# A change to a kernel

A Trainium2 kernel in raw Bass. Each change is traced through the code before it is run; then its result is given, and at the end why.

## The inputs

From the reference program:

~~~python
kernel_name = 'mk_decoder_postln_d4_seqx_r8_6f4fea'
~~~

The reference program's inputs, by name, type and shape:

~~~text
x: float32 [16, 128, 256]
ctx_2048: float32 [16, 128, 256]
mask_BxSxS2_ff0: float32 [16, 128, 128]
L0_attn_Wq: float32 [256, 2048]
L0_attn_Wk: float32 [256, 2048]
L0_attn_Wv: float32 [256, 2048]
L0_attn_Wa: float32 [256, 16]
L0_attn_ba: float32 [16]
L0_attn_Wb: float32 [256, 16]
L0_attn_bb: float32 [16]
L0_attn_Wg: float32 [256, 2048]
L0_attn_Wo: float32 [2048, 256]
L0_attn_qconv_w: float32 [2048, 1, 4]
L0_attn_qconv_b: float32 [2048]
L0_attn_kconv_w: float32 [2048, 1, 4]
L0_attn_kconv_b: float32 [2048]
L0_attn_vconv_w: float32 [2048, 1, 4]
L0_attn_vconv_b: float32 [2048]
L0_attn_ln_g: float32 [128]
L0_attn_ln_b: float32 [128]
L0_xattn_Wq: float32 [256, 256]
L0_xattn_bq: float32 [256]
L0_xattn_Wk: float32 [256, 256]
L0_xattn_bk: float32 [256]
L0_xattn_Wv: float32 [256, 256]
L0_xattn_bv: float32 [256]
L0_ffn_ln_gamma: float32 [256]
L0_ffn_ln_beta: float32 [256]
L0_ffn_spline_bases: float32 [64, 4, 16]
L0_ffn_spline_slopes: float32 [64, 4, 16]
L0_ffn_output_scale: float32 [64]
L1_attn_W_Q: float32 [16, 256, 16]
L1_attn_W_K: float32 [16, 256, 16]
L1_attn_W_V: float32 [16, 256, 16]
L1_attn_W_G: float32 [256, 256]
L1_attn_W_O: float32 [256, 256]
L1_attn_gn_weight: float32 [256]
L1_attn_gn_bias: float32 [256]
L1_xattn_wq: float32 [256, 256]
L1_xattn_bq: float32 [256]
L1_xattn_wkv: float32 [512, 256]
L1_xattn_bkv: float32 [512]
L1_xattn_wp: float32 [256, 256]
L1_xattn_bp: float32 [256]
L1_ffn_wq_gate: int32 [704, 256]
L1_ffn_s_gate: float32 [704]
L1_ffn_wq_up: int32 [704, 256]
L1_ffn_s_up: float32 [704]
L1_ffn_wq_down: int32 [256, 704]
L1_ffn_s_down: float32 [256]
L2_attn_w_q_down: float32 [192, 256]
L2_attn_q_norm_w: float32 [192]
L2_attn_w_q_up: float32 [3072, 192]
L2_attn_w_kv_down: float32 [128, 256]
L2_attn_kv_norm_w: float32 [64]
L2_attn_w_kv_up: float32 [4096, 64]
L2_attn_w_o: float32 [256, 2048]
L2_ffn_W_g: float32 [1024, 256]
L2_ffn_W_u: float32 [1024, 256]
L2_ffn_W_d: float32 [256, 1024]
L3_attn_W_in: float32 [8512, 256]
L3_attn_conv_w: float32 [4352, 1, 4]
L3_attn_conv_b: float32 [4352]
L3_attn_dt_bias: float32 [64]
L3_attn_A_log: float32 [64]
L3_attn_D_param: float32 [64]
L3_attn_norm_w: float32 [4096]
L3_attn_W_out: float32 [256, 4096]
L3_xattn_gamma: float32 []
L3_ffn_W1: float32 [1024, 256]
L3_ffn_B1: float32 [1024]
L3_ffn_W2: float32 [256, 1024]
L3_ffn_B2: float32 [256]
~~~

## The kernel

This version passes the check below. Parts that the changes do not touch are left out, as marked.

~~~python
from contextlib import ExitStack
import numpy as np
import concourse.bass as bass
from concourse import mybir
F32 = mybir.dt.float32
BF16 = mybir.dt.bfloat16
I32 = mybir.dt.int32
ALU = mybir.AluOpType
ACT = mybir.ActivationFunctionType
AX = mybir.AxisListType
NB = 16
T = 128
D = 256
TOK = NB * T
# ... lines 15 to 18 left out
        self.sem, self.base, self.total, self.seen = sem, base, total, 0
    def at(self, n):
        assert 0 < n <= self.total, (n, self.total)
        return self.sem, self.base + n
# ... lines 23 to 28 left out
        self.sem, self.n = sem, 0
# ... lines 30 to 33 left out
def bc(ap, n, inner=False):
    if inner:
        return ap.unsqueeze(2).broadcast_to([ap.shape[0], ap.shape[1], n])
    return ap.unsqueeze(1).broadcast_to([ap.shape[0], n, ap.shape[1]])
def g4(ap):
    return ap.rearrange("p (b t) -> p b t", b=4)
def blk(j, n=128):
    return slice(n * j, n * j + n)
# ... lines 42 to 48 left out
        self.ident = self.at("ident", [128, 128], F32)
        self.identb = self.at("identb", [128, 128], BF16)
        self.negf = self.at("negf", [128, 128], F32)
        self.neg = self.at("neg", [128, 128], BF16)
        self.tril = self.at("trilT", [128, 128], F32)
        self.ones = self.at("ones", [128, 128], F32)
        self.R = self.at("R", [128, 4, D], F32)
        self.st = self.at("st", [128, 4, 12], F32)
        self.rsq = self.at("rsq", [128, 16], F32)
        self.free0 = self.low
        self.ps = ctx.enter_context(nc.psum_tensor("ps", [128, 8, 512], F32))
        sem = lambda name: ctx.enter_context(nc.semaphore(name))
# ... lines 61 to 66 left out
        self.own = {e: sem("own_" + e) for e in ("scalar", "vector", "gpsimd")}
        self.room = {}
    def at(self, name, shape, dt, off=None):
        size = int(np.prod(shape[1:])) * (2 if dt == BF16 else 4)
        size = -(-size // 32) * 32
        if off is None:
            if self.low < self.hole[1] and self.low + size > self.hole[0]:
                self.low = self.hole[1]
            off, self.low = self.low, self.low + size
        self.names += 1
        assert off + size <= 229360, (name, off + size)
        return self.nc.alloc_sbuf_tensor_at(f"{name}_{self.names}", list(shape), dt, offset=off)
# ... lines 79 to 84 left out
        sem, base = spare.pop(0) if spare else (self.ctx.enter_context(self.nc.semaphore(f"{engine}_{name}")), 0)
        return Signal(sem, base, total)
    def hand_on(self, stage):
        for engine, signals in stage.signals.items():
            self.spare.setdefault(engine, []).extend((s.sem, s.base + s.total) for s in signals)
    def bank(self, n):
        return self.ps[:, n, :]
# ... lines 92 to 137 left out
    def rsqrt(self, dve, own, x, eps, w, scale=None):
# ... lines 139 to 156 left out
        for j, (row, ready) in enumerate(rows):
# ... lines 158 to 165 left out
    def norm_vector(self, dve, own, n, g, sums, R=None):
        R = R or self.R
# ... lines 168 to 178 left out
        self.c, self.n, self.signals, self.prev, core.newest = core, n, {}, core.newest, self
        self.ins, self.ps = core.ins, core.ps
        core.low, core.hole = core.free0 + self.PLACE, (0, 0)
# ... lines 182 to 202 left out
        for to, of in pairs:
# ... lines 204 to 215 left out
class Delta(Stage):
# ... lines 217 to 223 left out
        self.wv, self.wg, self.wo = c.sets(6, "dwv", 2, 128), c.sets(6, "dwg", 2, 128), c.sets(6, "dwo", D)
        self.id32 = c.f32("did", 32, 32)
        at, self.first, self.batch = 0, [], []
# ... lines 227 to 232 left out
    def load(self, sp):
        c, i = self.c, self.ins
        cols = lambda n, h: i[f"L0_attn_W{n}"].rearrange("(c p) n -> p c n", p=128)[:, :, blk(h)]
# ... lines 236 to 243 left out
        for t in range(-4, self.U + self.LAG):
# ... lines 245 to 261 left out
            if 0 <= n < self.U:
# ... lines 263 to 266 left out
                for k in range(4):
                    to = self.Nd[m % 2, n - self.first[m], :, k, :, :].rearrange("b s t -> s b t")
# ... lines 269 to 287 left out
    def blocks_in(self, sp, v):
# ... lines 289 to 291 left out
        for k in range(4):
            of = self.TTd[m % 2, v - self.first[m], :, k, :, :].rearrange("b c t -> c b t")
            sp.dma_start(g4(self.TT[v % 4][blk(k, 32), :])[:, :, blk(k, 32)], of).then_inc(self.t_sem[v % 4], 16)
        for k in range(3):
            of = self.Td[m % 2, v - self.first[m], :, k, :, :].rearrange("b t c -> t b c")
# ... lines 297 to 299 left out
        self.col = c.f32("dcol", NB, 3, 16)
        self.hl, self.one = c.f32("dhl", 2), c.f32("done", 128)
        self.S3 = c.at("dS3", [96, TOK], BF16)
        self.sel = c.at("dsel", [96, 16], BF16)
# ... lines 304 to 309 left out
        self.KQ, self.E, self.V, self.W = c.sets(2, "dKQ", 4, 2, 128), c.sets(2, "dE", 4, 132), c.sets(2, "dV", 512), c.sets(2, "dW", 512)
        self.G, self.O, self.L, self.GO = c.sets(2, "dG", 512), c.sets(2, "dO", 512), c.f32("dL", 512), c.f32("dGO", 512)
        self.TT, self.T, self.X = c.sets(4, "dTT", 512), c.sets(4, "dT", 4, 64), c.sets(2, "dX", 4, 64)
# ... lines 313 to 315 left out
        self.A, self.B1, self.cum, self.Bt = over("dA", 13, F32), over("dB1", 13, F32, 2048), over("dcum", 12, F32), over("dBt", 12, F32, 2048)
        self.hi, self.mid, self.lo = (over("d" + n, 11, BF16, 1024 * k) for k, n in enumerate(("hi", "mid", "lo")))
        t, s, v, p = ((lambda name, n, e=e: self.sig(e, name, n)) for e in ("tensor", "scalar", "vector", "gpsimd"))
        self.ab_mm, self.ab_tr = t("ab", 1), t("ab_turned", 1)
        self.abs_, self.beta, self.soft = s("abs", 1), s("beta", 1), s("softplus", 1)
        self.cummed, self.cols, self.split, self.ready = v("cum", 1), v("cols", 1), v("split", 4), v("ready", 1)
        self.blank = p("blank", 1)
        self.kp, self.qp, self.vp, self.gp, self.eb = t("k", U), t("q", U), t("v", U), t("gate", U), t("decay", U)
        self.sc, self.vt, self.x32, self.y32, self.x64, self.y64 = t("score", 2 * U), t("v_turned", U), t("x32", U), t("y32", U), t("x64", U), t("y64", U)
# ... lines 325 to 327 left out
        self.wc, self.os, self.gt, self.ex = s("w", U), s("o", U), s("gate", U), s("exp", U)
        self.dk, self.dq, self.dv, self.sk, self.sq, self.sv = v("k", U), v("q", U), v("v", U), v("k_silu", U), v("q_silu", U), v("v_silu", U)
        self.nr, self.on, self.go, self.summed = v("scores", 2 * U), v("o", U), v("gated", U), v("summed", 4)
# ... lines 331 to 340 left out
    def tensor(self, pe):
        c, bank, room = self.c, self.c.bank, self.c.room
# ... lines 343 to 359 left out
        room[2] = room[3] = self.cummed.at(1)
        room[4] = room[5] = self.cols.at(1)
        pe.wait_ge(*self.blank.at(1))
        for step, u, r, g, h in self.order():
# ... lines 364 to 391 left out
            elif step == "x32":
                pe.wait_ge(*room[7])
                pe.wait_ge(self.dma[11 + u % 4], 112 * (u // 4 + 1))
                for b in range(4):
                    for k in range(2):
                        lo, hi = blk(2 * k, 32), blk(2 * k + 1, 32)
# ... lines 398 to 400 left out
            elif step == "y32":
                pe.wait_ge(*self.xc32.at(u + 1))
                TT = g4(self.TT[u % 4][:, :])
                for b in range(4):
                    for k in range(2):
                        lo, hi = blk(2 * k, 32), blk(2 * k + 1, 32)
                        pe.matmul(bank(7)[lo, 128 + 32 * b:160 + 32 * b], self.X[s][hi, b, 0:32], TT[hi, b, hi], start=True, stop=True,
                                  tile_position=(64 * k + 32, 64 * k))
                    lo, hi = blk(0, 32), blk(1, 32)
                    t = pe.matmul(bank(7)[hi, 256 + 32 * b:288 + 32 * b], TT[hi, b, hi], self.X[s][hi, b, 0:32], start=True, stop=True,
                                  tile_position=(32, 32))
                t.then_inc(*self.y32.up)
            elif step == "x64":
                pe.wait_ge(*self.yc32.at(u + 1))
                lo, hi = blk(0, 64), blk(1, 64)
# ... lines 416 to 418 left out
            elif step == "y64":
                pe.wait_ge(*self.xc64.at(u + 1))
                lo, hi, TT = blk(0, 64), blk(1, 64), g4(self.TT[u % 4][:, :])
# ... lines 422 to 468 left out
    def scalar(self, act, own):
        c, bank, small = self.c, self.c.bank, self.small
# ... lines 471 to 480 left out
        for step, u, r, g, h in self.order():
# ... lines 482 to 523 left out
            elif step == "y32":
                act.wait_ge(*self.y32.at(u + 1))
                TT, p = g4(self.TT[u % 4][:, :]), bank(7).rearrange("p (i b n) -> p i b n", i=4, b=4)
                for k in range(2):
                    lo, hi = blk(2 * k, 32), blk(2 * k + 1, 32)
# ... lines 529 to 554 left out
    def vector(self, dve, own):
        c, bank, col, small = self.c, self.c.bank, self.col, self.small
        C1 = 128.0 ** -0.5 / 2
        def then(ins):
            dve.wait_ge(own.sem, own(ins))
# ... lines 560 to 585 left out
        to = lambda n: col[:, :, n, :].rearrange("p (g j) h -> p g j h", j=4)
# ... lines 587 to 592 left out
        def taps(p, acc, k, done):
            acc, p = g4(acc[:, :]), g4(p)
# ... lines 595 to 602 left out
        for step, u, r, g, h in self.order():
# ... lines 604 to 668 left out
    def gpsimd(self, pool, own):
        def then(ins):
            pool.wait_ge(own.sem, own(ins))
# ... lines 672 to 678 left out
        for m, n in enumerate(self.BATCHES):
# ... lines 680 to 685 left out
            for s in range(1, 31):
                part = tmp[:, 0:(31 - s) * s].rearrange("p (t c) -> p t c", c=s)
# ... lines 688 to 704 left out
        self.S, self.P, self.PT, self.m = c.sets(2, "aS", 4, T), c.sets(2, "aP", 4, T), c.sets(2, "aPT", 512), c.sets(2, "am", 12)
        t, s, v = ((lambda name, n, e=e: self.sig(e, name, n)) for e in ("tensor", "scalar", "vector"))
        self.qk, self.vp, self.sc, self.pt, self.o = t("qk", 16), t("v", 8), t("s", 4), t("pt", 4), t("o", 4)
        self.qkc, self.ex, self.ptc = s("qk", 16), s("exp", 4), s("pt", 4)
# ... lines 709 to 715 left out
        c, bank, room = self.c, self.c.bank, self.c.room
        pe.wait_ge(self.dma[0], 64)
        for step, g, s in self.order():
# ... lines 719 to 759 left out
        c, bank = self.c, self.c.bank
        self.before(act)
        act.wait_ge(self.dma[0], 64)
        for step, g, s in self.order():
# ... lines 764 to 783 left out
        c, bank = self.c, self.c.bank
        self.before(dve)
        dve.wait_ge(self.dma[0], 64)
        for step, g, s in self.order():
# ... lines 788 to 808 left out
class Spline(Stage):
# ... lines 810 to 834 left out
        self.sums, self.xg, self.one, self.tabs, self.ranged = v("sums", 1), v("xg", 4), v("onehot", 4), v("tab", 1), v("range", 8)
# ... lines 836 to 847 left out
        c, bank, room = self.c, self.c.bank, self.c.room
        self.before(pe)
        for step, g, s in self.order():
# ... lines 851 to 876 left out
        c, bank = self.c, self.c.bank
# ... lines 878 to 880 left out
        for step, g, s in self.order():
# ... lines 882 to 894 left out
    def vector(self, dve, own):
        c, bank, run, BIG = self.c, self.c.bank, self.run, self.BIG
# ... lines 897 to 901 left out
        def then(ins):
            dve.wait_ge(own.sem, own(ins))
        for step, g, s in self.order():
# ... lines 905 to 947 left out
            elif step in ("look", "close"):
# ... lines 949 to 952 left out
                mn, mx, sc = (GT[:, :, n:n + 1].rearrange("p b n -> p (b n)") for n in (129, 130, 128))
# ... lines 954 to 988 left out
        for step, g, s in self.order():
# ... lines 990 to 1008 left out
        self.head, self.rp, self.dm = c.f32("rhead", 8), c.f32("rrp", 2, T), c.f32("rdm", 16, T)
# ... lines 1010 to 1025 left out
        self.pj, self.vg, self.sc, self.o, self.yt = t("qk", 32), t("vg", 16), t("s", 64), t("o", 16), t("y", 16)
        self.gt, self.wo = t("gt", 8), t("wo", 4)
# ... lines 1028 to 1030 left out
        self.qe, self.gp = p("qe", 16), p("norm", 4)
# ... lines 1032 to 1052 left out
        c, bank, room = self.c, self.c.bank, self.c.room
        pe.wait_ge(self.dma[0], 96)
        for step, u, k in self.order():
# ... lines 1056 to 1122 left out
        c, bank = self.c, self.c.bank
        self.before(act)
        for step, u, k in self.order():
# ... lines 1126 to 1147 left out
        c, bank = self.c, self.c.bank
        self.before(dve)
        dve.wait_ge(self.dma[0], 96)
        def then(ins):
            dve.wait_ge(own.sem, own(ins))
        for step, u, k in self.order():
# ... lines 1154 to 1209 left out
        for step, u, k in self.order():
# ... lines 1211 to 1219 left out
class Cross(Stage):
# ... lines 1221 to 1235 left out
        self.wT, self.kb, self.qb, self.row, self.ws = c.f32("xwT", 2, 512), c.f32("xkb", 2, 2), c.f32("xqb", 2, 2), c.f32("xrow", 2), c.f32("xws", 12)
# ... lines 1237 to 1239 left out
        self.E, self.Y, self.MX, self.rc = c.sets(2, "xE", 4, 4, T), c.sets(2, "xY", 3, T), c.sets(2, "xMX", 2, T), c.sets(2, "xrc", 16)
# ... lines 1241 to 1243 left out
        self.sc, self.sh, self.tr, self.o, self.yt, self.otr, self.wo = (
            t("scores", 16), t("largest", 16), t("turned", 32), t("o", 16), t("y", 16), t("ot", 8), t("wo", 4))
# ... lines 1246 to 1250 left out
    def order(self):
# ... lines 1252 to 1259 left out
        for t in range(NB + 9):
# ... lines 1261 to 1265 left out
            for step, u, n in (("t", t - 1, 0), ("s", t, 0), ("o", t - 2, 0), ("t", t - 1, 1), ("o", t - 2, 1), ("a", 0, 0), ("sh", t, 0), ("b", 0, 0),
                               ("y", t - 2, 0)):
                if step in ("a", "b"):
                    part = a if step == "a" else b
# ... lines 1270 to 1278 left out
    def scales(self, dve, own, out, x, s):
        n = x.shape[1]
        am, sc, rc = s[:, 0:n], s[:, n:2 * n], s[:, 2 * n:3 * n]
# ... lines 1282 to 1307 left out
    def tensor(self, pe):
# ... lines 1309 to 1311 left out
        for step, u, k in self.order():
# ... lines 1313 to 1383 left out
            elif step == "o":
# ... lines 1385 to 1388 left out
                for i in range(2):
                    for e in range(2):
                        for r in range(4):
                            E = self.E[y][:, r, 2 * i + e, :]
# ... lines 1393 to 1669 left out
        def then(ins):
            pool.wait_ge(own.sem, own(ins))
# ... lines 1672 to 1675 left out
class Latent(Stage):
# ... lines 1677 to 1728 left out
    TURNS = ((0, 128), (128, 64), (192, 128))
    def tensor(self, pe):
# ... lines 1731 to 1733 left out
        for step, g, u, e in self.order():
            s, gs, pr = u % 4, g % 2, u % 8
            if step == "a":
                n, i = divmod(g, 2)
                rows = 64 if i else 128
# ... lines 1739 to 1761 left out
            elif step in ("tr0", "tr1", "tr2"):
                i = int(step[2])
                lo, n = self.TURNS[i]
# ... lines 1765 to 1829 left out
    def scalar(self, act, own):
# ... lines 1831 to 1834 left out
        for step, g, u, e in self.order():
            s, gs = u % 4, g % 2
            if step == "a":
                n, i = divmod(g, 2)
                rows = 64 if i else 128
# ... lines 1840 to 1842 left out
            elif step == "b":
                act.wait_ge(*self.bm.at(g + 1))
                act.activation(self.B[:, blk(g, 2), :], bank(2 + g).rearrange("p (q n) -> p q n", q=2), ACT.Copy,
                               scale=self.nw[:, 2:3]).then_inc(*self.bcs.up)
# ... lines 1847 to 1892 left out
    def vector(self, dve, own):
# ... lines 1894 to 1896 left out
        def then(ins):
            dve.wait_ge(own.sem, own(ins))
        for step, g, u, e in self.order():
# ... lines 1900 to 1924 left out
            elif step == "sw":
                dve.wait_ge(*self.up.at(3 * u + 1))
                if u >= 4:
                    dve.wait_ge(*self.acc.at(u - 3))
                dve.tensor_tensor(g4(self.M2[s][:, :]), g4(bank(2)), bc(self.cs[:, 1, :], 4), ALU.mult).then_inc(*self.m2.up)
            elif step == "q":
                rot = blk(e, 64)
                dve.wait_ge(*self.up.at(3 * u + e + 2))
                if u >= 4:
                    dve.wait_ge(*self.sc.at(2 * u - 8 + e + 1))
# ... lines 1935 to 1938 left out
            elif step == "s":
                me = self.m[s][:, e, :]
                dve.wait_ge(*self.sc.at(2 * u + e + 1))
                then(dve.tensor_reduce(me[:, 0:4], g4(bank(4)), AX.X, ALU.max, negate=True))
                dve.tensor_scalar(me[:, 0:4], me[:, 0:4], self.SC, None, ALU.mult).then_inc(*self.mx.up)
                dve.wait_ge(*self.ex.at(2 * u + e + 1))
                if u >= 4:
                    dve.wait_ge(*self.pn.at(2 * u - 8 + e + 1))
                dve.reciprocal(me[:, 8:12], me[:, 4:8]).then_inc(*self.rc.up)
# ... lines 1948 to 1952 left out
            elif step == "close":
                dve.wait_ge(*self.acc.at(u + 1))
# ... lines 1955 to 1957 left out
    def gpsimd(self, pool, own):
        self.before(pool)
        for step, g, u, e in self.order():
            if step == "s":
                pool.wait_ge(*self.rc.at(2 * u + e + 1))
                P = self.P[u % 4][:, e, :, :]
                pool.tensor_tensor(P, P, bc(self.m[u % 4][:, e, 8:12], 128, True), ALU.mult).then_inc(*self.pn.up)
class Channels(Stage):
# ... lines 1966 to 1973 left out
    def load(self, sp):
# ... lines 1975 to 1977 left out
        part = lambda g: (self.ctx[:, blk(g, 4), :], ctx[:, blk(g, 4), :])
# ... lines 1979 to 2007 left out
    def tensor(self, pe):
        c, bank, room = self.c, self.c.bank, self.c.room
        self.before(pe)
        for step, b, k in self.order():
# ... lines 2012 to 2020 left out
            elif step == "s":
# ... lines 2022 to 2030 left out
                t.then_inc(*self.sc.up)
# ... lines 2032 to 2053 left out
            elif step == "o":
                if k == 0:
                    pe.wait_ge(*room[6])
                    pe.wait_ge(*self.ve.at(b + 1))
                    pe.wait_ge(*self.ex.at(4 * b + 4))
# ... lines 2059 to 2071 left out
    def scalar(self, act, own):
        c, bank = self.c, self.c.bank
        self.before(act)
        for step, b, k in self.order():
            y = b % 2
            if step == "vt":
# ... lines 2078 to 2080 left out
                act.copy(self.V[y][:, :, :], bank(7)[:, 0:256].rearrange("p (n c) -> p n c", n=2)).then_inc(*self.vk.up)
            elif step == "t":
# ... lines 2083 to 2088 left out
                a.then_inc(*self.ex.up)
            elif step == "turn":
                c.turn_scalar(act, self.n, b, (7, 7))
    def vector(self, dve, own):
# ... lines 2093 to 2102 left out
        for step, b, k in self.order():
            x, y = b % 3, b % 2
            g, j = divmod(b, 4)
            if step == "s":
                dve.wait_ge(*self.sc.at(2 * b + k + 1))
# ... lines 2108 to 2124 left out
            elif step == "rm":
                dve.wait_ge(own.sem, recip)
                p, R = bank(6)[:, 0:256], self.R[g % 2][:, j, :]
# ... lines 2128 to 2133 left out
                dve.tensor_tensor(R, R, c.X[:, b, :], ALU.add).then_inc(*self.sum.up)
# ... lines 2135 to 2168 left out
class Ternary(Stage):
# ... lines 2170 to 2253 left out
    def scalar(self, act, own):
# ... lines 2255 to 2260 left out
        for step, u, h in self.order():
            g, b = divmod(u, 4)
            if step == "qt":
# ... lines 2264 to 2266 left out
                act.copy(self.QT[u % 2][:, :, :], bank(4).bitcast(BF16).rearrange("p (i t) -> p i t", i=2)).then_inc(*self.qtc.up)
            elif step == "gu":
# ... lines 2269 to 2272 left out
                act.activation(self.G[h][:, :], bank(2 * h), ACT.Silu, scale=self.m[g % 2][:, 8 + b:9 + b]).then_inc(*self.gs.up)
            elif step == "pt" and h == 0:
# ... lines 2275 to 2277 left out
                act.copy(self.PT[u % 2][:, 0:4, :].rearrange("p n t -> p (n t)"), bank(4)).then_inc(*self.pca.up)
            elif step == "turn":
                c.turn_scalar(act, self.n, u, (6, 7))
    def vector(self, dve, own):
        c, bank = self.c, self.c.bank
        def then(ins):
            dve.wait_ge(own.sem, own(ins))
        for step, u, h in self.order():
            g, b = divmod(u, 4)
            if step == "prep":
# ... lines 2288 to 2296 left out
                then(dve.tensor_reduce(m[:, 0:4], XN[:, :, :], AX.X, ALU.max, apply_absolute_value=True))
                if u >= 2:
                    dve.wait_ge(*self.gs.at(8 * u - 8))
                then(dve.reciprocal(m[:, 8:12], m[:, 0:4]))
                then(dve.tensor_scalar(m[:, 4:8], m[:, 8:12], 127.0, None, ALU.mult))
                dve.reciprocal(m[:, 8:12], m[:, 4:8]).then_inc(*self.iv.up)
# ... lines 2303 to 2305 left out
                then(dve.tensor_scalar(XN[:, :, :], XN[:, :, :], MAGIC, 127.0, ALU.subtract, ALU.min))
# ... lines 2307 to 2322 left out
            elif step == "close":
                dve.wait_ge(*self.dw.at(4 * u + 4))
                sums = [own(dve.tensor_tensor(c.R[:, x, :], bank(6 + x // 2)[:, blk(x % 2, 256)], c.X[:, 4 * u + x, :], ALU.add))
                        for x in range(4)]
                c.norm_vector(dve, own, self.n, u, sums)
class Scan(Stage):
    PLACE, REST, EARLY, LOADS = 71296, 0, True, 3
    def weights(self):
        c = self.c
        self.w, self.wo = c.f32("min", 2, 8512), c.f32("mwo", 32, D)
        self.cw, self.s, self.h = c.f32("mcw", 34, 4), c.f32("ms", 98), c.f32("mh", 2)
    def load(self, sp):
# ... lines 2335 to 2337 left out
        self.fetch(sp, 0, (self.w[:, :, 8192:8512], win[:, :, 8192:8512]), (self.cw[:, :, :], i["m_cw"]), (self.s[:, :], i["m_s"]),
                   (self.h[0:64, :], i["m_h"]), (self.h[64:128, :], i["m_h"]))
        self.fetch(sp, 1, (self.w[:, :, 0:4096], win[:, :, 0:4096]), (self.w[:, :, 4096:8192], win[:, :, 4096:8192]))
# ... lines 2341 to 2347 stand in the diff
        self.E = c.sets(4, "mE", 2, 512)
        self.seq = [(0, 32), (0, 33)]
        for g in range(4):
# ... lines 2351 to 2362 stand in the diff
        self.zs, self.cv, self.xs, self.cb, self.m1, self.xd, self.ys = (
            v("z", 128), v("conv", 136), v("silu", 136), v("cb", 4), v("m", 128), v("xd", 128), v("y", 128))
        self.sq0, self.m0, self.sqa = p("sq0", 4), p("m", 128), p("sq", 128)
    def order(self):
        seq, units = self.seq, self.units_before
        for t in range(len(seq) + 6):
            for step, q in (("z", t), ("e0", t - 1), ("x", t), ("e1", t - 1), ("acc", t - 3), ("tr", t - 1), ("x2", t), ("y", t - 2),
                            ("close", t - 3), ("turn", t - 5)):
# ... lines 2371 to 2380 stand in the diff
        c, bank, room = self.c, self.c.bank, self.c.room
        self.before(pe)
        pe.wait_ge(self.dma[0], 80)
        for n in range(2):
            pe.wait_ge(*room[n])
# ... lines 2386 to 2405 stand in the diff
            elif step == "x":
                pe.wait_ge(*room[3])
                self.columns(pe, bank(3), self.w[:, :, 4096 + 128 * i:4224 + 128 * i], g).then_inc(*self.xm.up)
                room[3] = self.cv.at(q + 1)
            elif step == "cb":
                pe.wait_ge(*room[4])
                pe.wait_ge(*self.xs.at(q + 1))
                for j in range(4):
# ... lines 2414 to 2428 stand in the diff
                for j in range(4):
                    t = pe.transpose(bank(6)[:, blk(j)], self.acc[s][:, blk(j)], c.ident[:, :])
                t.then_inc(*self.tr.up)
                room[6] = self.xd.at(u + 1)
            elif step == "y":
# ... lines 2434 to 2437 left out
                for j in range(4):
                    for e in range(2):
                        t = pe.matmul(bank(7)[blk(e, 64), blk(j)], self.tn[s][:, 128 * j + 64 * e:128 * j + 64 * e + 64],
                                      self.E[s][:, e, blk(j)], start=True, stop=True)
                t.then_inc(*self.y.up)
                room[7] = self.ys.at(u + 1)
            elif step == "acc":
                pe.wait_ge(*self.ys.at(u + 1))
                if u == 0:
                    pe.wait_ge(*self.won.at(1))
# ... lines 2448 to 2450 left out
                for j in range(4):
                    t = pe.matmul(bank(j // 2)[:, blk(j % 2, 256)], self.acc[s][:, blk(j)], self.wo[:, i, :],
                                  start=i == 0 and j % 2 == 0, stop=i == 31 and j % 2 == 1, skip_group_check=True)
                t.then_inc(*self.accd.up)
                if i == 31:
                    room[0] = room[1] = self.summed.at(g + 1)
            elif step == "close":
                pe.wait_ge(*room[6])
                pe.wait_ge(*self.sqa.at(u + 1))
                for j in range(4):
                    t = pe.matmul(bank(6)[:, j:j + 1], self.SQ[g % 2][:, blk(j)], c.ones[:, 0:1], start=True, stop=True)
                t.then_inc(*self.sm.up)
                room[6] = self.summed.at(g + 1)
# ... lines 2464 to 2467 left out
    def scalar(self, act, own):
        c, bank = self.c, self.c.bank
        self.before(act)
        act.wait_ge(self.dma[0], 80)
# ... lines 2472 to 2489 stand in the diff
                act.activation(self.Z[s][:, :], bank(2), ACT.Tanh, scale=0.5).then_inc(*self.zt.up)
            elif step == "x":
# ... lines 2492 to 2496 left out
                act.activation(self.acc[s][:, :], bank(3), ACT.Identity, scale=self.cw[:, i, 3:4], bias=self.s[:, i:i + 1]).then_inc(*self.ci.up)
            elif step == "x2":
                act.wait_ge(*self.cv.at(q + 1))
                if self.gone(q):
                    act.wait_ge(*self.sqa.at(self.gone(q)))
                act.activation(self.tn[s][:, :], self.acc[s][:, :], ACT.Tanh, scale=0.5).then_inc(*self.th.up)
# ... lines 2503 to 2508 stand in the diff
                    x = act.activation(self.E[s][:, e, blk(j)], bank(4 + e)[:, blk(j)], ACT.Exp, bias=self.col[:, 4 * g + j, 0, 2 * i + e:2 * i + e + 1])
                x.then_inc(*self.ex.up)
            elif step == "y":
                act.wait_ge(*self.ys.at(u + 1))
                act.activation(self.tn[s][:, :], self.acc[s][:, :], ACT.Square).then_inc(*self.sq.up)
            elif step == "turn":
                c.turn_scalar(act, self.n, g, (6, 7))
    def vector(self, dve, own):
        c, bank = self.c, self.c.bank
        self.before(dve)
# ... lines 2519 to 2570 stand in the diff
                acc, p = g4(self.acc[s][:, :]), g4(bank(3))
                dve.wait_ge(*self.ci.at(q + 1))
                for j in (2, 1, 0):
                    x = dve.scalar_tensor_tensor(out=acc[:, :, 3 - j:T], in0=p[:, :, 0:T - 3 + j], scalar=self.cw[:, i, j:j + 1],
                                                 in1=acc[:, :, 3 - j:T], op0=ALU.mult, op1=ALU.add)
# ... lines 2576 to 2578 left out
            elif step == "x2":
                dve.wait_ge(*self.th.at(q + 1))
                if i == 32 and g:
                    dve.wait_ge(*self.cbm.at(g))
                out = self.acc[s][:, :] if i < 32 else self.BC[:, i - 32, :]
# ... lines 2584 to 2589 stand in the diff
                                         op0=ALU.mult, op1=ALU.mult).then_inc(*self.cb.up)
            elif step == "e1":
                dve.wait_ge(*self.ex.at(2 * u + 2))
                dve.wait_ge(*self.cb.at(g + 1))
# ... lines 2594 to 2599 stand in the diff
                dve.wait_ge(*self.y.at(u + 1))
                then(dve.scalar_tensor_tensor(out=self.acc[s][:, :], in0=self.acc[s][:, :], scalar=self.s[:, 34 + i:35 + i], in1=bank(7),
                                              op0=ALU.mult, op1=ALU.add))
                dve.wait_ge(*self.zs.at(u + 1))
                dve.scalar_tensor_tensor(out=self.acc[s][:, :], in0=self.acc[s][:, :], scalar=0.5, in1=self.Z[s][:, :],
                                         op0=ALU.mult, op1=ALU.mult).then_inc(*self.ys.up)
            elif step == "close":
# ... lines 2607 to 2609 left out
                r = c.rsqrt(dve, own, bank(6)[:, 0:4], 1e-5, [sw[:, blk(n, 4)] for n in range(3)], scale=1.0 / 4096)
                dve.wait_ge(own.sem, r)
                for j in range(4):
                    x = dve.scalar_tensor_tensor(out=c.R[:, j, :], in0=bank(j // 2)[:, blk(j % 2, 256)], scalar=sw[:, j:j + 1],
                                                 in1=c.X[:, 4 * g + j, :], op0=ALU.mult, op1=ALU.add)
                x.then_inc(*self.summed.up)
                dve.wait_ge(*self.summed.at(g + 1))
                c.norm_vector(dve, own, self.n, g, [0] * 4)
# ... lines 2618 to 2633 stand in the diff
        w.then_inc(*self.won.up)
# ... lines 2635 to 2640 stand in the diff
            elif step == "e0":
                pool.wait_ge(*self.ex.at(2 * u + 1))
                pool.wait_ge(*self.cb.at(g + 1))
                pool.tensor_tensor(g4(self.E[s][:, 0, :]), g4(self.E[s][:, 0, :]), self.CB[g % 2][:, :, :], ALU.mult).then_inc(*self.m0.up)
            elif step == "y":
# ... lines 2646 to 2650 left out
                pool.tensor_tensor(self.SQ[g % 2][:, :], self.SQ[g % 2][:, :], self.tn[s][:, :], ALU.add).then_inc(*self.sqa.up)
class Quant(Stage):
# ... lines 2653 to 2694 left out
    def tensor(self, pe):
        c, bank, room = self.c, self.c.bank, self.c.room
        self.before(pe)
        for step, u, h in self.order():
            g, b = divmod(u, 4)
            if step == "wt":
                pe.wait_ge(*self.wm.at(3 * u + 1))
                pe.wait_ge(*room[7])
                pe.transpose(bank(7)[0:1, 0:128], self.g1[:, u:u + 1], c.ident[:, :]).then_inc(*self.wt.up)
            elif step == "wb":
                pe.wait_ge(*self.wm.at(3 * u + 2))
                pe.matmul(bank(7)[:, 128:129], c.ones[0:1, :], self.g1[0:1, 2 + u:3 + u], start=True, stop=True).then_inc(*self.wt.up)
# ... lines 2707 to 2744 left out
    def scalar(self, act, own):
        c, bank = self.c, self.c.bank
        self.before(act)
        for step, u, h in self.order():
            if step == "qt":
# ... lines 2750 to 2752 left out
                act.copy(self.QT[u % 2][:, :, :], bank(4).bitcast(BF16).rearrange("p (i t) -> p i t", i=2)).then_inc(*self.qtc.up)
# ... lines 2754 to 2756 left out
            elif step == "hq":
# ... lines 2758 to 2760 left out
                act.copy(self.HT[u % 2][:, :, :], bank(5).bitcast(BF16).rearrange("p (n t) -> p n t", n=8)).then_inc(*self.htc.up)
    def vector(self, dve, own):
# ... lines 2763 to 2765 left out
        def then(ins):
            dve.wait_ge(own.sem, own(ins))
# ... lines 2768 to 2773 left out
        for step, u, h in self.order():
            g, b = divmod(u, 4)
            if step == "wt":
                dve.tensor_reduce(g1[:, u:u + 1], flat2[u], AX.X, ALU.max, apply_absolute_value=True).then_inc(*self.wm.up)
                dve.wait_ge(*self.wt.at(2 * u + 1))
                dve.tensor_reduce(g1[0:1, 2 + u:3 + u], bank(7)[0:1, 0:128], AX.X, ALU.max).then_inc(*self.wm.up)
# ... lines 2780 to 2867 left out
def _constants():
# ... lines 2869 to 2879 left out
    scale = xs[None, :] ** (pos[:, None] / np.float32(64))
# ... lines 2881 to 2907 left out
def _layout(a):
# ... lines 2909 to 2911 left out
    cols = lambda v: v.reshape(-1, 128).T
    rows = lambda v: np.broadcast_to(v[None, :], (128, v.shape[0]))
# ... lines 2914 to 2985 left out
~~~

## The check

Each version is built for the chip and then run in the instruction-level simulator with its race detector on. The run must end, and the outputs must be finite and agree with the reference within bounds. A version can fail by a data race, a semaphore race, a deadlock, NaN or inf, wrong values, a read of memory that it has not written, or a refusal by the build. The simulator fills memory that was never written with NaN and refuses most reads of bytes that still belong to an earlier tile.

## Change 1, to the kernel above

~~~diff
--- before.py
+++ after.py
@@ -2341,7 +2341,9 @@
         self.fetch(sp, 2, (self.wo[:, :, :], i["m_wo"].rearrange("(i p) n -> p i n", p=128)))
     def buffers(self):
         c = self.c
-        self.S3, self.sel = c.at("mS3", [96, 2, TOK], BF16), c.at("msel", [96, 32], BF16)
+        self.S3, self.sel = c.at("mS3", [128, 2, TOK], BF16), c.at("msel", [128, 8], BF16)
+        self.neg4 = c.at("mneg4", [128, 4, T], BF16)
+        self.spread = c.R[:, :, :].rearrange("p j d -> p (j d)").bitcast(BF16)[:, 0:1536].rearrange("p (g f k r) -> p g f k r", g=2, f=2, k=3)
         self.col, self.ah = c.f32("mcol", NB, 2, 64), c.f32("mah", 2)
         self.BC, self.CB, self.SQ, self.sw = c.f32("mBC", 2, 512), c.sets(2, "mCB", 4, T), c.sets(2, "mSQ", 512), c.f32("msw", 16)
         self.acc, self.tn, self.Z = c.sets(4, "macc", 512), c.sets(4, "mtn", 512), c.sets(4, "mZ", 512)
@@ -2351,12 +2353,16 @@
             self.seq += [(g, i) for i in range(32)]
             if g < 3:
                 self.seq[-4:-4] = [(g + 1, 32), (g + 1, 33)]
+        flat = lambda tile: tile[:, :, :].rearrange("p b t -> p (b t)")
+        self.chain = ((self.Z[0][:, :], self.E[0][:, 0, :], self.E[0][:, 1, :], self.E[3][:, 0, :], self.E[3][:, 1, :]),
+                      (self.SQ[1][:, :], flat(self.CB[1]), self.Z[1][:, :], self.E[1][:, 0, :], self.E[1][:, 1, :]))
         self.units_before = [sum(i < 32 for _, i in self.seq[:q]) for q in range(len(self.seq))]
         t, s, v, p = ((lambda name, n, e=e: self.sig(e, name, n)) for e in ("tensor", "scalar", "vector", "gpsimd"))
-        self.dm, self.dtr = t("dt", 2), t("dt_turned", 2)
-        self.abs_, self.e0, self.ln = s("dt_abs", 2), s("dt_exp", 2), s("dt_ln", 2)
-        self.sc, self.cols, self.parts, self.split = v("dt_scan", 2), v("dt_cols", 2), v("dt_parts", 2), v("dt_split", 2)
-        self.aexp, self.won, self.split2, self.summed = s("a", 1), p("wo", 1), p("dt_split", 2), v("summed", 4)
+        self.dm, self.dtr, self.dsp = t("dt", 2), t("dt_turned", 2), t("dt_spread", 8)
+        self.abs_, self.e0, self.ln, self.rel = s("dt_abs", 2), s("dt_exp", 2), s("dt_ln", 2), s("dt_relu", 2)
+        self.sc, self.parts, self.seld = v("dt_scan", 2), v("dt_parts", 2), v("sel", 1)
+        self.cols, self.split = s("dt_cols", 2), s("dt_split", 8)
+        self.aexp, self.tables, self.won, self.summed = s("a", 1), p("tables", 2), p("wo", 1), v("summed", 4)
         self.zm, self.xm, self.cbm, self.eb, self.tr, self.y, self.accd, self.sm = (
             t("z", 128), t("x", 136), t("cb", 4), t("e", 256), t("turn", 128), t("y", 128), t("acc", 128), t("sum", 4))
         self.zt, self.ci, self.th, self.ex, self.sq = s("z", 128), s("conv0", 136), s("tanh", 136), s("exp", 256), s("sq", 128)
@@ -2371,10 +2377,16 @@
                 if not 0 <= q < len(seq):
                     continue
                 g, i = seq[q]
+                if step == "x2" and t < 3:
+                    yield "chain", t, 0, 0, 0
                 if i < 32 and (step not in ("close", "turn") or i == 31) or step in ("x", "x2"):
                     yield step, q, units[q], g, i
                 elif i == 33 and step == "e0":
                     yield "cb", q, units[q], g, i
+                if step == "x" and t == 0:
+                    yield "parts", 0, 0, 0, 0
+                elif step == "x2" and t == 2:
+                    yield "parts", 1, 0, 0, 0
     def gone(self, q):
         return self.units_before[q - 3] if q >= 4 else 0
     def tensor(self, pe):
@@ -2386,20 +2398,31 @@
             for e in range(2):
                 t = self.columns(pe, bank(n)[blk(e, 64), :], self.w[:, :, 8448:8512], 2 * n + e)
             t.then_inc(*self.dm.up)
-            room[n] = self.parts.at(n + 1)
-        for n in range(2):
-            for b in (4 + 2 * n, 5 + 2 * n):
-                pe.wait_ge(*room[b])
-            pe.wait_ge(*self.sc.at(n + 1))
-            for j in range(4):
-                pe.transpose(bank(4 + 2 * n)[:, blk(j)], self.Z[n][:, blk(j)], c.ident[:, :])
-                t = pe.transpose(bank(5 + 2 * n)[:, blk(j)], self.acc[n][:, blk(j)], c.ident[:, :])
-            t.then_inc(*self.dtr.up)
-            room[4 + 2 * n] = room[5 + 2 * n] = self.cols.at(n + 1)
+            room[n] = self.rel.at(n + 1)
         pe.wait_ge(self.dma[1], 32)
         for step, q, u, g, i in self.order():
             s = q % 4
-            if step == "z":
+            if step == "parts":
+                x, e, cum, d, r = self.chain[q]
+                to = 6 if q else 4
+                for b in (to, to + 1):
+                    pe.wait_ge(*room[b])
+                pe.wait_ge(*self.sc.at(q + 1))
+                for j in range(4):
+                    pe.transpose(bank(to)[:, blk(j)], cum[:, blk(j)], c.ident[:, :])
+                    t = pe.transpose(bank(to + 1)[:, blk(j)], x[:, blk(j)], c.ident[:, :])
+                t.then_inc(*self.dtr.up)
+                room[to] = room[to + 1] = self.cols.at(q + 1)
+                pe.wait_ge(*self.parts.at(q + 1))
+                pe.wait_ge(*self.tables.at(1))
+                for gp in range(2):
+                    for f in range(2):
+                        pe.wait_ge(*room[6 + f])
+                        for k, part in enumerate((r.bitcast(BF16)[:, 0:512], r.bitcast(BF16)[:, 512:1024], e.bitcast(BF16)[:, 0:512])):
+                            t = pe.matmul(bank(6 + f), self.spread[:, gp, f, k, :], part, start=k == 0, stop=k == 2)
+                        t.then_inc(*self.dsp.up)
+                        room[6 + f] = self.split.at(4 * q + 2 * gp + f + 1)
+            elif step == "z":
                 pe.wait_ge(*room[2])
                 self.columns(pe, bank(2), self.w[:, :, blk(i)], g).then_inc(*self.zm.up)
                 room[2] = self.zs.at(u + 1)
@@ -2414,15 +2437,24 @@
                     t = pe.matmul(bank(4)[:, blk(j)], self.BC[:, 0, blk(j)], self.BC[:, 1, blk(j)], start=True, stop=True)
                 t.then_inc(*self.cbm.up)
                 room[4] = self.cb.at(g + 1)
-            elif step in ("e0", "e1"):
-                e = int(step[1])
-                h, gs, p = 2 * i + e, blk(g, 512), bank(4 + e)
-                if i == 0 and e == 0:
-                    pe.wait_ge(*(self.split if g < 2 else self.split2).at(g % 2 + 1))
-                pe.wait_ge(*room[4 + e])
-                pe.matmul(p, self.sel[:, h % 32:h % 32 + 1].broadcast_to([96, 128]), self.S3[:, h // 32, gs], start=True, stop=False)
-                pe.matmul(g4(p), c.identb[:, :], bc(c.neg[:, :], 4), start=False, stop=True).then_inc(*self.eb.up)
-                room[4 + e] = self.ex.at(2 * u + e + 1)
+            elif step == "e0":
+                a, f, m = i // 16, i // 8 % 2, i % 8
+                if i == 0:
+                    pe.wait_ge(*self.split.at(2 * g + 2))
+                if u == 0:
+                    pe.wait_ge(*self.seld.at(1))
+                    pe.wait_ge(*self.tables.at(2))
+                for e in range(2):
+                    pe.wait_ge(*room[4 + e])
+                    row = blk(2 * a + e, 32)
+                    pe.matmul(bank(4 + e), self.sel[row, m:m + 1].broadcast_to([32, 128]), self.S3[row, f, blk(g, 512)], start=True, stop=False)
+                for e in range(2):
+                    row = blk(2 * a + e, 32)
+                    for k in range(4):
+                        t = pe.matmul(g4(bank(4 + e)[blk(k, 32), :]), c.identb[row, row], bc(self.neg4[row, k, :], 4), start=False, stop=True,
+                                      tile_position=(row.start, 32 * k))
+                    t.then_inc(*self.eb.up)
+                    room[4 + e] = self.ex.at(2 * u + e + 1)
             elif step == "tr":
                 pe.wait_ge(*room[6])
                 pe.wait_ge(*self.xs.at(q + 1))
@@ -2472,18 +2504,29 @@
         act.activation(self.ah[:, 0:1], self.h[:, 1:2], ACT.Exp).then_inc(*self.aexp.up)
         for n in range(2):
             act.wait_ge(*self.dm.at(n + 1))
-            act.activation(self.tn[n][:, :], bank(n), ACT.Abs, bias=self.h[:, 0:1]).then_inc(*self.abs_.up)
+            act.activation(self.chain[n][1], bank(n), ACT.Abs, bias=self.h[:, 0:1]).then_inc(*self.abs_.up)
         for n in range(2):
+            e = self.chain[n][1]
             act.wait_ge(*self.abs_.at(n + 1))
-            act.activation(self.tn[n][:, :], self.tn[n][:, :], ACT.Exp, scale=-1.0).then_inc(*self.e0.up)
+            act.activation(e, e, ACT.Exp, scale=-1.0).then_inc(*self.e0.up)
         for n in range(2):
+            x, e, u, d, r = self.chain[n]
             act.wait_ge(*self.e0.at(n + 1))
-            act.activation(self.Z[n][:, :], self.tn[n][:, :], ACT.Ln, bias=1.0).then_inc(*self.ln.up)
-        act.wait_ge(*self.split.at(2))
-        act.wait_ge(*self.cols.at(2))
+            act.activation(u, e, ACT.Ln, bias=1.0).then_inc(*self.ln.up)
+            act.activation(x, bank(n), ACT.Relu, bias=self.h[:, 0:1]).then_inc(*self.rel.up)
         for step, q, u, g, i in self.order():
             s = q % 4
-            if step == "z":
+            if step == "parts":
+                act.wait_ge(*self.dtr.at(q + 1))
+                for k, by in ((0, -1.0), (1, 0.5)):
+                    to = self.col[:, blk(q, 8), k, :].rearrange("p (e j) h -> p j e h", e=2)
+                    x = act.activation(to, bank((6 if q else 4) + k).rearrange("p (j e h) -> p j e h", j=4, e=2), ACT.Copy, scale=by)
+                x.then_inc(*self.cols.up)
+                for n in range(4):
+                    gp, f = divmod(n, 2)
+                    act.wait_ge(*self.dsp.at(4 * q + n + 1))
+                    act.copy(self.S3[:, f, blk(2 * q + gp, 512)], bank(6 + f)).then_inc(*self.split.up)
+            elif step == "z":
                 act.wait_ge(*self.zm.at(u + 1))
                 if self.gone(q):
                     act.wait_ge(*self.ys.at(self.gone(q)))
@@ -2503,6 +2546,8 @@
             elif step in ("e0", "e1"):
                 e = int(step[1])
                 act.wait_ge(*self.eb.at(2 * u + e + 1))
+                if i == 0 and e == 0:
+                    act.wait_ge(*self.cols.at(g // 2 + 1))
                 if self.gone(q):
                     act.wait_ge(*self.y.at(self.gone(q)))
                 for j in range(4):
@@ -2519,52 +2564,46 @@
         dve.wait_ge(self.dma[0], 80)
         def then(ins):
             dve.wait_ge(own.sem, own(ins))
-        for k in range(3):
-            dve.tensor_copy(self.sel[blk(k, 32), :], c.identb[blk(k, 32), blk(k, 32)])
+        def chain(n, k):
+            x, e, u, d, r = self.chain[n]
+            if k == 0:
+                dve.wait_ge(*self.e0.at(n + 1))
+                then(dve.tensor_scalar(d, e, 1.0, 1.0, ALU.add, ALU.subtract))
+                dve.wait_ge(*self.ln.at(n + 1))
+                o = own(dve.scalar_tensor_tensor(out=u, in0=d, scalar=0.0, in1=u, op0=ALU.is_equal, op1=ALU.max))
+                dve.wait_ge(own.sem, o)
+                then(dve.scalar_tensor_tensor(out=d, in0=d, scalar=0.0, in1=d, op0=ALU.is_equal, op1=ALU.add))
+                then(dve.reciprocal(d, d))
+            elif k == 1:
+                then(dve.tensor_tensor(d, d, e, ALU.mult))
+                then(dve.tensor_tensor(d, d, u, ALU.mult))
+                dve.wait_ge(*self.rel.at(n + 1))
+                then(dve.tensor_tensor(x, x, d, ALU.add))
+                then(dve.tensor_scalar(e, x, self.ah[:, 1:2], None, ALU.mult))
+                for j in range(4):
+                    y = dve.tensor_tensor_scan(u[:, blk(j)], c.ones[:, :], e[:, blk(j)], 0.0, ALU.mult, ALU.add)
+                y.then_inc(*self.sc.up)
+            else:
+                hi, mid, lo = r.bitcast(BF16)[:, 0:512], r.bitcast(BF16)[:, 512:1024], e.bitcast(BF16)[:, 0:512]
+                dve.wait_ge(*self.sc.at(n + 1))
+                then(dve.tensor_copy(hi, u))
+                then(dve.tensor_tensor(d, u, hi, ALU.subtract))
+                then(dve.tensor_copy(mid, d))
+                then(dve.tensor_tensor(d, d, mid, ALU.subtract))
+                dve.tensor_copy(lo, d).then_inc(*self.parts.up)
+        rows = c.ident[:, :].rearrange("p (r k m) -> p m r k", r=4, k=4)
+        then(dve.tensor_reduce(c.rsq[:, 0:8], rows[:, :, :, 0:3], AX.XY, ALU.add))
+        dve.tensor_copy(self.sel[:, :], c.rsq[:, 0:8]).then_inc(*self.seld.up)
         dve.tensor_scalar(self.s[:, 34:66], self.s[:, 34:66], 0.5, None, ALU.mult)
         dve.wait_ge(*self.aexp.at(1))
-        dve.tensor_scalar(self.ah[:, 1:2], self.ah[:, 0:1], -1.0, None, ALU.mult)
-        for n in range(2):
-            x, e, u, d, q = self.acc[n][:, :], self.tn[n][:, :], self.Z[n][:, :], self.E[n][:, 0, :], self.E[n][:, 1, :]
-            dve.wait_ge(*self.dm.at(n + 1))
-            dve.wait_ge(*self.abs_.at(n + 1))
-            dve.tensor_scalar(x, bank(n), self.h[:, 0:1], 0.0, ALU.add, ALU.max)
-            dve.wait_ge(*self.e0.at(n + 1))
-            then(dve.tensor_scalar(d, e, 1.0, 1.0, ALU.add, ALU.subtract))
-            dve.scalar_tensor_tensor(out=q, in0=d, scalar=0.0, in1=e, op0=ALU.is_equal, op1=ALU.mult)
-            then(dve.scalar_tensor_tensor(out=d, in0=d, scalar=0.0, in1=d, op0=ALU.is_equal, op1=ALU.add))
-            then(dve.reciprocal(d, d))
-            then(dve.tensor_tensor(d, d, e, ALU.mult))
-            dve.wait_ge(*self.ln.at(n + 1))
-            then(dve.tensor_tensor(d, d, u, ALU.mult))
-            then(dve.tensor_tensor(d, d, q, ALU.add))
-            then(dve.tensor_tensor(x, x, d, ALU.add))
-            then(dve.tensor_scalar(e, x, self.ah[:, 1:2], None, ALU.mult))
-            for j in range(4):
-                y = dve.tensor_tensor_scan(u[:, blk(j)], c.ones[:, :], e[:, blk(j)], 0.0, ALU.mult, ALU.add)
-            y.then_inc(*self.sc.up)
-            dve.wait_ge(*self.sc.at(n + 1))
-            hi, mid, lo = (q.bitcast(BF16)[:, 0:512], q.bitcast(BF16)[:, 512:1024], e.bitcast(BF16)[:, 0:512])
-            then(dve.tensor_copy(hi, u))
-            then(dve.tensor_tensor(d, u, hi, ALU.subtract))
-            then(dve.tensor_copy(mid, d))
-            then(dve.tensor_tensor(d, d, mid, ALU.subtract))
-            dve.tensor_copy(lo, d).then_inc(*self.parts.up)
-            dve.wait_ge(*self.parts.at(n + 1))
-            for g in ((0, 1) if n == 0 else ()):
-                for k, of in enumerate((hi, mid, lo)):
-                    for f in range(2):
-                        y = dve.tensor_copy(self.S3[blk(k, 32), f, blk(g, 512)], of[64 * g + 32 * f:64 * g + 32 * f + 32, :])
-                y.then_inc(*self.split.up)
-            dve.wait_ge(*self.dtr.at(n + 1))
-            for k, f in ((0, -1.0), (1, 0.5)):
-                to = self.col[:, blk(n, 8), k, :].rearrange("p (e j) h -> p j e h", e=2)
-                y = dve.tensor_scalar(to, bank(4 + 2 * n + k).rearrange("p (j e h) -> p j e h", j=4, e=2), f, None, ALU.mult)
-            y.then_inc(*self.cols.up)
-        dve.wait_ge(*self.split2.at(2))
+        then(dve.tensor_scalar(self.ah[:, 1:2], self.ah[:, 0:1], -1.0, None, ALU.mult))
+        for k in range(3):
+            chain(0, k)
         for step, q, u, g, i in self.order():
             s = q % 4
-            if step == "z":
+            if step == "chain":
+                chain(1, q)
+            elif step == "z":
                 dve.wait_ge(*self.zt.at(u + 1))
                 dve.scalar_tensor_tensor(out=self.Z[s][:, :], in0=self.Z[s][:, :], scalar=1.0, in1=bank(2), op0=ALU.add, op1=ALU.mult).then_inc(*self.zs.up)
             elif step == "x":
@@ -2584,6 +2623,8 @@
                 dve.scalar_tensor_tensor(out=out, in0=self.tn[s][:, :], scalar=1.0, in1=self.acc[s][:, :], op0=ALU.add, op1=ALU.mult).then_inc(*self.xs.up)
             elif step == "cb":
                 dve.wait_ge(*self.cbm.at(g + 1))
+                if g == 1:
+                    dve.wait_ge(*self.dsp.at(8))
                 if g >= 2:
                     dve.wait_ge(*self.m0.at(32 * g - 32))
                 dve.scalar_tensor_tensor(out=self.CB[g % 2][:, :, :], in0=g4(bank(4)), scalar=0.25, in1=bc(c.tril[:, :], 4),
@@ -2594,6 +2635,8 @@
                 dve.tensor_tensor(g4(self.E[s][:, 1, :]), g4(self.E[s][:, 1, :]), self.CB[g % 2][:, :, :], ALU.mult).then_inc(*self.m1.up)
             elif step == "tr":
                 dve.wait_ge(*self.tr.at(u + 1))
+                if i == 0:
+                    dve.wait_ge(*self.cols.at(g // 2 + 1))
                 dve.tensor_tensor(self.tn[s][:, :].rearrange("p (b h q) -> p b h q", b=4, h=2), bank(6).rearrange("p (b h q) -> p b h q", b=4, h=2),
                                   self.col[:, blk(g, 4), 1, 2 * i:2 * i + 2].unsqueeze(3).broadcast_to([128, 4, 2, 64]), ALU.mult).then_inc(*self.xd.up)
             elif step == "y":
@@ -2618,16 +2661,20 @@
     def gpsimd(self, pool, own):
         c = self.c
         self.before(pool)
+        zero = own(pool.memset(self.spread[:, :, :, :, :], 0.0))
+        pool.wait_ge(own.sem, zero)
+        for g in range(2):
+            for f in range(2):
+                heads = c.identb[:, blk(g, 64)].rearrange("p (a f m e) -> p f a e m", a=2, f=2, e=2)[:, f]
+                for k in range(3):
+                    to = self.spread[:, g, f, k, :].rearrange("p (a e k m) -> p k a e m", a=2, e=2, k=4)[:, k]
+                    x = pool.tensor_copy(to, heads)
+        x.then_inc(*self.tables.up)
+        for r in range(4):
+            for k in range(4):
+                x = pool.tensor_copy(self.neg4[blk(r, 32), k, :], c.neg[blk(k, 32), :])
+        x.then_inc(*self.tables.up)
         pool.wait_ge(self.dma[0], 80)
-        pool.wait_ge(*self.parts.at(2))
-        q, e = self.E[1][:, 1, :], self.tn[1][:, :]
-        parts = (q.bitcast(BF16)[:, 0:512], q.bitcast(BF16)[:, 512:1024], e.bitcast(BF16)[:, 0:512])
-        for g in (2, 3):
-            for k, of in enumerate(parts):
-                for f in range(2):
-                    pool.wait_ge(own.sem, own(pool.tensor_copy(self.S3[blk(k, 32), f, blk(g, 512)],
-                                                               of[64 * (g - 2) + 32 * f:64 * (g - 2) + 32 * f + 32, :])))
-            pool.nop().then_inc(*self.split2.up)
         pool.wait_ge(self.dma[2], 16)
         for i in range(32):
             w = pool.tensor_scalar(self.wo[:, i, :], self.wo[:, i, :], self.s[:, 66 + i:67 + i], 1.0, ALU.mult, ALU.mult)
@@ -2635,6 +2682,8 @@
         for step, q, u, g, i in self.order():
             s = q % 4
             if step == "cb":
+                if g == 1:
+                    pool.wait_ge(*self.dtr.at(2))
                 if g >= 2:
                     pool.wait_ge(*self.sm.at(g - 1))
                 pool.memset(self.SQ[g % 2][:, :], 0.0).then_inc(*self.sq0.up)
~~~

### Trace

1. The hunks, all in `Scan`.
- Buffers: `S3` becomes [128, 2, 2048] bf16 and `sel` [128, 8]. `neg4` [128, 4, 128] is new. `spread` is a bf16 view over `c.R`.
- `chain`: two sets of five views over Z, E, SQ[1] and CB[1]. New signals are `dsp` (8), `rel`, `seld`, `tables`. `cols` and `split` (8) move to ScalarE.
- `order`: yields "parts" at t=0 and t=2, and "chain" at t=0,1,2.
- Tensor prologue: `room[n]` becomes `rel`. Step "parts" holds transposes into banks 4/5 or 6/7 and spread matmuls into 6/7.
- Tensor "e0": row-tiled selection and mask matmuls into banks 4/5.
- Scalar: Abs, Exp, Ln and Relu on chain views. "parts" copies into `col` and `S3`. One wait on `cols`.
- Vector: `chain()`, the build of `sel`, waits on `dsp.at(8)` and `cols`.
- GpSimd: builds `spread` and `neg4`, drops `split2`, waits on `dtr.at(2)`.

2. Order of steps. `seq` starts (0,32), (0,33), (0,0).
- t=0: x(0), parts 0, chain 0, x2(0).
- t=1: x(1), chain 1, x2(1).
- t=2: z(2), cb(q=1), x(2), chain 2, x2(2), parts 1.
- t=3: z(3), e0(2), x(3), e1(2), tr(2), x2(3).

3. Counts. `dsp` and `split` each rise 4 times per parts step, 8 in all. `tables`, `rel` and `cols` reach 2. `eb` rises twice per unit, 256 in all. `split.at(2*g+2)` gives 2, 4, 6, 8. Column group g is written at n = 2gp+f of q = g//2, so count 2g+2 covers both f. All totals agree.

4. Is there a cycle?
- Parts 0 on TensorE needs `sc.at(1)` and `parts.at(1)`, from the vector prologue, which, apart from `before` and the load `dma[0]`, needs only the scalar prologue.
- `room[6]` and `room[7]` become `split.at(1..4)`, raised by ScalarE after `dsp`.
- "cb" waits on `room[4]`, which is `cols.at(1)`.
- Parts 1 needs `sc.at(2)` (t=1) and `parts.at(2)` (t=2). The vector steps before the latter, z(2), cb and x(2), depend on TensorE steps issued before parts 1.
- `dsp.at(8)` and `dtr.at(2)` are awaited at g=1, about 30 steps later.

No cycle is found.

5. PSUM readers in the prologue. The removed vector read of `bank(n)` becomes the scalar Relu. ScalarE alone reads banks 0/1, and `room[n] = rel.at(n+1)` guards the first "acc". In parts, ScalarE reads banks `to` and `to+1` after `dtr`. For q=1 the spread matmuls wait on `room[6+f]`, which is `cols.at(2)`. For q=0, e0(2) waits on `room[4]` = `cb.at(1)` and `room[5]` = `cols.at(1)`.

6. Chain 0's views against the loop's reuse.
- x = Z[0]: TensorE reads it in parts 0. The next write is scalar z(4), after ScalarE waited on `dtr.at(1)`.
- E[0] (e, cum): the next write is Exp at e0(4), after `dsp.at(4)` on ScalarE.
- E[3] (d, r): written at e0(3), after the same wait. `dsp` itself follows `parts.at(1)`, the last vector read of d.

Each reuse has a semaphore behind it.

7. Chain 1's views.
- Z[1] (cum) is next written at z(5), and E[1] at e0(5). Both follow the scalar parts 1 waits on `dtr.at(2)` and `dsp.at(8)`.
- SQ[1] (x): the memset at g=1 waits on `dtr.at(2)`.
- CB[1] (e, lo): the vector write at g=1 waits on `dsp.at(8)`.
- The removed waits `split.at(2)`, `cols.at(2)` and `split2.at(2)` guarded `acc`, `tn`, Z and E. The chains no longer use `acc` or `tn`, and the rest is covered above.

8. Same-engine hazards in `chain`.
- k=0: every op is waited, and the write of u follows `ln`.
- k=1: `e` is overwritten after Ln read it, ordered by the `ln` wait in k=0. x follows `rel`. `ah[:,1:2]` is written under `then`.
- k=2: `lo` overwrites e after `sc.at(n+1)`.
- ScalarE: Relu and Ln touch different tiles.

9. Arithmetic. The old result was d'⁻¹·e·u + q, with q = e where d = 0. The new code sets u = max(d==0, u). Where d = 0, u = 1 and d' = 1, so the product is e. Elsewhere max(0, Ln(1+e)) is u. Relu(bank+h) equals the old add and max.

10. `spread`. It takes 1536 of R's 2048 bf16 columns: 2·2·3·128.
- The zeroing memset is waited through `own` before the copies. The twelve copies write disjoint [gp,f,k] slices.
- The source is `identb` column 64g + 32a + 16f + 2m + e. The target is column 64a + 32e + 8k + m.
- The matmul therefore puts part k of head 32a+16f+2m+e, half gp, on partition 32(2a+e)+8k+m. Rows with k=3 get zeros.
- R is next written at "close" of g=0, long after `dsp.at(8)` through the y/acc chain.
- The previous stage's use of R precedes `self.before(pool)`. The body of `before` is left out.

11. `sel`. Column 32r+8k+m of `ident` is summed over r and k<3, so `sel[p,m]` = 1 when p%32 = 8k+m with k<3. At unit i, head 2i+e = 32(i//16) + 16(i//8%2) + 2(i%8) + e, matching a, f and m. For i=0, e=1 the row block is 32:64 and f=0. For i=31, e=1 it is 96:128 with f=1, m=7. The sum hi+mid+lo is reproduced. `rsq[:,0:8]` is written under `then` and read on VectorE, and `seld` gates TensorE.

12. `neg4`. GpSimd copies `neg` rows 32k.. into partitions 32r.., which shifts partitions. The removed GpSimd block did shifts of 32-multiples between quadrants too. No copy reads what another wrote, so the cross-core warning of the Trainium skill, "GPSIMD Engine Reference", does not bite. Both `tables` increments sit on the last copy of their group, and Pool is FIFO per core.

13. Accumulation in "e0". The first matmul, `start=True` with M=128, clears and sets all four quadrants of bank 4+e. The four mask matmuls add `neg` rows 32k.. on quadrant k through `identb[row,row]`. The values match the old mask. Banks 4 and 5 are separate zero regions, so interleaving e=0 and e=1 is safe. The old code had one `stop=True` per group. Now four follow one start, one per quadrant, without `skip_group_check`. How groups are tracked is not printed.

14. Row tiles. The Trainium skill, "PSUM — Partial Sum Buffer", forbids different row tiles in one bank at once. Within a unit, bank 4+e gets only row 2a+e. Between units `room[4+e]` = `ex` separates them, also when a changes at i=16. "cb" and "parts" in bank 4 are fenced by `room`.

15. Tile positions. The selection matmul has no `tile_position`, with operands starting at partitions 0, 32, 64 and 96. Both operands share the start. The Trainium skill, "TensorE: Matmul & The Clock Gate", allows those four positions. The mask matmuls give (row.start, 32k), matching their operands.

16. `col` readers. ScalarE waits on `cols.at(g//2+1)` before the first Exp of a group, and VectorE before the first "tr". Rows 4g+j lie in block g//2.

17. Space. Per partition, `neg4` adds 1024 bytes, `sel` falls from 64 to 32, and `S3` is unchanged. The total cannot be formed from the printed lines.

18. Weighing. No printed line shows a certain fault. The riskiest new access is TensorE's read of `lo` in CB[1] against the vector write at g=1, closed by `dve.wait_ge(*self.dsp.at(8))`. The remaining doubt lies in the group checking of the per-quadrant stops, and in the implicit position at partition 96. The forecast is a pass.

Verdict before the run: it passes the check (chance of passing: 62 in 100).

### Result

The version failed with a data race.

~~~text
RaceCondition: Serialization hazard (Pool instruction with Q7 core 2 reading SBUF partitions 32-47 then Pool instruction with Q7 core 0 reading SBUF partitions 32-47): the earlier instruction is Pool instruction #929 and engine Pool is only synchronized with Pool instructions through #917 when the current instruction issues; two Q7 cores both reading, or both writing, the same 16 SBUF partitions at the same time can corrupt data and hang the Pool engine (seen on trn2 hardware). Make the Pool engine wait for the earlier instruction's completion before it issues the current one.
Earlier instruction:
I-47305 :  PL TensorCopy out=[dt.bfloat16@R_9_57_set+1424:[[2048, 128], [32, 4], [1, 8]]] in=[dt.bfloat16@identb_4_52_set+80:[[128, 128], [32, 2], [1, 2], [2, 8]]]  update:S[gpsimd_Spline_pr]++1
Current instruction:
I-47307 :  PL TensorCopy out=[dt.bfloat16@mneg4_371_419_set+128:[[512, 32], [1, 128]]] in=[dt.bfloat16@neg_6_54_set+4096:[[128, 32], [1, 128]]] 
~~~

## Trying a fix

The message names two Pool copies. The earlier one, #929, is the last `spread` copy: offset 1424 is slice g=1, f=1, k=2. It starts at partition 0, so core 2 reads `identb` on partitions 32-47. The current one reads `neg` at offset 4096 = 32·128, thus `neg[blk(1, 32), :]` for r=0, k=1. Cores count from the operand's start, so core 0 reads 32-47. Pool had waited only through #917, the zeroing memset; twelve copies lead to #929. The change's `neg4` loop set this off. Its writes at r>=1 meet the full-width `spread` writes the same way. Among the sixteen copies, each partition block keeps its core. The same slip returns after them: the full-width `wo` scaling follows with no wait on their completion. A repair must wait at both changes of width, and `tables` already counts both last copies.

~~~diff
--- before.py
+++ after.py
@@ -2671,8 +2671,10 @@
                     x = pool.tensor_copy(to, heads)
         x.then_inc(*self.tables.up)
+        pool.wait_ge(*self.tables.at(1))
         for r in range(4):
             for k in range(4):
                 x = pool.tensor_copy(self.neg4[blk(r, 32), k, :], c.neg[blk(k, 32), :])
         x.then_inc(*self.tables.up)
+        pool.wait_ge(*self.tables.at(2))
         pool.wait_ge(self.dma[0], 80)
         pool.wait_ge(self.dma[2], 16)
~~~

The first wait completes the full-width copies before any 32-row copy issues; the second completes the 32-row copies before `wo` is scaled. Both wait only on Pool's own earlier increments, so no cycle arises, and `tables` still ends at 2 with no added space. TensorE's wait for count 1 stays safe, since the second increment follows the first. The remaining risk is a fault hidden so far, in the row-tiled masks of "e0" or the chain views. A pass is more likely than not. Chance of passing: 72 in 100.

The patched version passed the check.

The run confirms that the two waits clear the race in the simulator; the patched version was not run on a chip. They cure the fault: real completions now separate full-width and 32-row Pool instructions. The cost is Pool overlap at those two points, and the whole change is kept. No run tested the second wait alone, so its need before the `wo` scaling rests on the core count.

## Why change 1 failed

The rule that decides the case is the message's own: two Q7 cores may not both read, or both write, the same 16 SBUF partitions at once, whatever tensors they touch. The Trainium skill, "GPSIMD Engine Reference", says that a core starts the next instruction once its own share is done, so consecutive Pool copies can overlap.

Before the change, each shifted copy sat inside `pool.wait_ge(own.sem, own(...))`.

The message says such overlap can corrupt data and hang Pool on trn2. This kernel was not run on a chip.

The trace in hindsight. Step 12 went wrong: "No copy reads what another wrote, so the cross-core warning ... does not bite." That holds of the page's warning, but the step took read-after-write for the only hazard between Q7 cores. It also leaned on precedent: "The removed GpSimd block did shifts of 32-multiples between quadrants too." That block waited for every shifted copy and signalled with a trailing `nop`, although none of those copies reads another's output. The new loop kept the shift and dropped the waits, the one after its last copy included, and it put no wait between the new full-width `spread` copies and its first copy. The patched version passes with waits at the loop's two ends alone. Step 7 listed removed waits only as buffer guards and left these out.

"Pool is FIFO per core" orders nothing between cores. Among Pool instructions, step 10 checked the `spread` copies only against each other and the memset, never against the shifted copies that follow.

Step 18 is therefore false in "No printed line shows a certain fault". Its two doubts, the per-quadrant stops and the implicit position at partition 96, concern lines that the patched version keeps, so they were not faults for this check. Its choice of the `lo` read in CB[1] as the riskiest new access was wrong too: the patched version keeps that read and its `dsp` wait, and the fault lay in the Pool copies, so the forecast of a pass failed.

To carry over. When a change adds GpSimd copies whose operands start on different partitions from those of neighbouring Pool instructions, work out which core reads and which core writes each 16 partitions. Where the reading core or the writing core of the same 16 partitions changes from one instruction to a later one, look for a completion wait between them, even if the instructions share no bytes. When removed code is cited as precedent, compare its waits as well as its operands.
